# A change to a kernel

A Trainium2 kernel in raw Bass. Each change is traced through the code before it is run; then its result is given, and at the end why.

## The inputs

From the reference program:

~~~python
kernel_name = 'mk_adj_ffn_d1_adj_r2_c386f8'
~~~

The reference program's inputs, by name, type and shape:

~~~text
x: float32 [64, 128, 128]
adj: int32 [64, 128, 128]
L0_gnn_weight: float32 [3, 128, 128]
L0_gnn_w_ih: float32 [384, 128]
L0_gnn_w_hh: float32 [384, 128]
L0_gnn_b_ih: float32 [384]
L0_gnn_b_hh: float32 [384]
L0_ffn_W1: float32 [128, 512]
L0_ffn_b1: float32 [512]
L0_ffn_Wg: float32 [512, 8]
L0_ffn_bg: float32 [8]
L0_ffn_Wd: float32 [8, 512, 128]
L0_ffn_bd: float32 [8, 128]
~~~

## The kernel

This version passes the check below. Parts that the changes do not touch are left out, as marked.

~~~python
import concourse.bass as bass
from concourse import mybir
from contextlib import ExitStack
fp32 = mybir.dt.float32
f32r = mybir.dt.float32r
bf16 = mybir.dt.bfloat16
i32 = mybir.dt.int32
u32 = mybir.dt.uint32
ALU = mybir.AluOpType
ACT = mybir.ActivationFunctionType
AX = mybir.AxisListType
P = 128
GR = 4
NT = GR * P
LAYERS = 3
QUAD = 4
UNITS = QUAD * LAYERS
def build(nc, x, adj, W, w_ih, w_hh, b_ih, b_hh, W1, b1, Wg, bg, Wd, bd, out):
    GRAPHS = x.shape[0]
    GROUPS = GRAPHS // GR
    QUADS = GROUPS // QUAD
# ... lines 22 to 24 left out
    CT = P // KC
    E = Wd.shape[0]
    EPS = 1e-5
    REGION = TOK + P
    ROW = P + 16
    MEAN, RSTD, PROB, TOKEN = P, P + 1, P + 2, P + 3
# ... lines 31 to 46 left out
    with ctx:
        def sb(name, shape, dt=fp32):
            return ctx.enter_context(nc.sbuf_tensor(name, shape, dt))
        def sem(name):
            return ctx.enter_context(nc.semaphore(name))
        ident = sb("ident", [P, P])
        half = sb("half", [P, QUAD * GR])
        before = sb("before", [P, P], bf16)
# ... lines 55 to 69 left out
        xrow = sb("xrow", [P, GRAPHS, ROW])
        xres = xrow[:, :, 0:P]
        adj_i = sb("adj_i", [P, GRAPHS, P], i32)
        A = sb("A", [P, QUAD, NT])
        hT = sb("hT", [P, QUAD, NT])
        hT_hi, hT_lo = sb("hT_hi", [P, QUAD, NT], f32r), sb("hT_lo", [P, QUAD, NT], f32r)
        bands, hn = sb("bands", [P, 2, NT]), sb("hn", [P, 2, NT])
        ag_hi, ag_lo = sb("ag_hi", [P, 2, NT], f32r), sb("ag_lo", [P, 2, NT], f32r)
        r_sb, cand = sb("r_sb", [P, 2, NT]), sb("cand", [P, 2, NT])
        n_sb, diff = sb("n_sb", [P, 2, NT]), sb("diff", [P, 2, NT])
# ... lines 80 to 87 stand in the diff
        sh, mt = (sb(n, [P, 2, GR, E]) for n in ("sh", "mt"))
# ... lines 89 to 95 stand in the diff
        ecap = sb("ecap", [P, E])
        base = sb("base", [P, E])
        iot = sb("iot", [P, GR * E], i32)
        ecap_i = sb("ecap_i", [P, E], i32)
        tri_i = sb("tri_i", [P, E, E], i32)
        tri = sb("tri", [P, E, E])
# ... lines 102 to 115 left out
        HT = adj_f[:, 0:2 * KC * NT].rearrange("p (b k n) -> p b k n", b=2, k=KC)
# ... lines 117 to 124 left out
        LG = (pX, pAG)
        TAB = pF[0:1, P:4 * P]
        hh_in, ih_in, wl_in = sem("hh_in"), sem("ih_in"), sem("wl_in")
        ffn_in = sem("ffn_in")
        padded = sem("padded")
        b_in = sem("b_in")
        x_in, adj_in = [sem("x_in"), sem("x_in_odd")], [sem("adj_in"), sem("adj_in_odd")]
        passed = sem("passed")
        blank_ok = sem("blank_ok")
        c_id, c_msk, c_gp, c_dv = sem("c_id"), sem("c_msk"), sem("c_gp"), sem("c_dv")
        hh_tr, ih_tr, wl_tr, wt_sb, wf_ps = (sem(n) for n in ("hh_tr", "ih_tr", "wl_tr", "wt_sb", "wf_ps"))
        whi_done, wlo_done = sem("whi_done"), sem("wlo_done")
        w1_hi_done, w1_lo_done = sem("w1_hi_done"), sem("w1_lo_done")
        hh_ps, r_ps, z_ps, in_ps, ag_ps, t_ps = (
            sem(n) for n in ("hh_ps", "r_ps", "z_ps", "in_ps", "ag_ps", "t_ps"))
        aghi_ok, r_ok, z_ok, n_ok, hthi_ok, h0_ok, h0hi_ok = (
            sem(n) for n in ("aghi_ok", "r_ok", "z_ok", "n_ok", "hthi_ok", "h0_ok", "h0hi_ok"))
# ... lines 142 to 156 stand in the diff
        e_in, e_xn, e_t, e_xhi, e_xlo, e_w1, e_h, e_y, e_yb, e_yo, e_out = (
            sem("e_" + n) for n in ("in", "xn", "t", "xhi", "xlo", "w1", "h", "y", "yb", "yo", "out"))
        e_home = sem("e_home")
        e_out = [e_out] + [sem(f"e_out{n}") for n in range(1, SETS)]
        e_in = [e_in] + [sem(f"e_in{n}") for n in range(1, RING)]
        def hold(eng, s, value):
            if not isinstance(value, int) or value > 0:
                eng.wait_ge(s, value)
# ... lines 165 to 170 left out
        UN = UNITS * QUADS
        KINDS = {"all": (0, 1, 2), "first": (0,), "later": (1, 2), "inner": (0, 1), "last": (2,)}
        def layer(u):
            return (u % UNITS) // QUAD
        def exists(u):
            return 0 <= u < UN
        def first(u):
            return exists(u) and layer(u) == 0
        def made(kind, u):
            return sum(1 for v in range(u + 1) if layer(v) in KINDS[kind])
        def by_graph(o):
            return o.rearrange("p (s g e) -> p g s e", s=QP, g=GR)
        def banded(u):
            return (u // 2 + 1) * QP * 16
        def group(u):
            return (u // UNITS) * QUAD + u % QUAD
# ... lines 187 to 194 stand in the diff
            return GATE_STATS + (g // QUAD) * UNITS + (g % QUAD) * 2
        FIRST_STEPS = 3
        RETIRE = (6, 12)
        ACT_UNITS = 2
# ... lines 199 to 204 stand in the diff
            return 0 <= s < n
        FFN_LOADS = 16 * (5 + KC)
        def slots(sg):
            return min(GR, SLOTS - sg * GR)
        def cols(sg):
            return slots(sg) * P
# ... lines 211 to 214 left out
        def _(sp):
            xv = x.rearrange("g n c -> n g c")
            av = adj.rearrange("g s t -> s g t")
            def load_x(g):
                sp.dma_start(xres[:, g * GR:(g + 1) * GR, :], xv[:, g * GR:(g + 1) * GR, :]).then_inc(x_in[g % 2], 16)
# ... lines 220 to 242 left out
            for u in range(UN):
# ... lines 244 to 246 left out
                k = u - (2 * UNITS - QUAD)
# ... lines 248 to 287 left out
        def _(pool):
# ... lines 289 to 298 left out
            nc.gpsimd.memset(half[:], -0.5).then_inc(c_gp, 1)
# ... lines 300 to 308 left out
            nc.gpsimd.memset(xrow[:, :, TOKEN + 1:ROW], 0.0).then_inc(g_tok, 1)
            def old_state(u):
                g, b = u % QUAD, u % 2
                hold(pool, n_ok, made("all", u))
                nc.gpsimd.tensor_tensor(diff[:, b, :], hT[:, g, :], n_sb[:, b, :], ALU.subtract).then_inc(diff_ok, 1)
                hold(pool, diff_ok, made("all", u))
                nc.gpsimd.tensor_tensor(diff[:, b, :], z_sb[:, g, :], diff[:, b, :], ALU.mult).then_inc(zd_ok, 1)
            def residual(u):
                hold(pool, hn_ok, u + 1)
# ... lines 318 to 328 stand in the diff
                    state_low(0)
            def state_low(u):
                hold(pool, hthi_ok, made("inner", u))
                nc.gpsimd.tensor_tensor(hT_lo[:, u % QUAD, :], hT[:, u % QUAD, :], hT_hi[:, u % QUAD, :].bitcast(fp32),
                                        ALU.subtract).then_inc(htlo_ok, 1)
# ... lines 334 to 379 stand in the diff
                    pool.wait_ge(g_prob, g + 1)
                    pool.wait_ge(g_pos, g + 1)
                    settle(pool)
                    for j in range(GR):
                        nc.gpsimd.indirect_dma_start(
                            out=sorted_rows, out_offset=bass.IndirectOffsetOnAxis(ap=pos[:, g, j:j + 1], axis=0),
                            in_=xrow[:, g * GR + j, :], in_offset=None).then_inc(g_early if g < EARLY else g_late, 16)
            def step(s):
                if inside(s - 1, SGROUPS):
                    b = (s - 1) % SETS
                    pool.wait_ge(e_home, s)
                    for j in range(slots(s - 1)):
                        pool.wait_ge(e_yo, (s - 1) * GR + j + 1)
                        settle(pool)
                        nc.gpsimd.indirect_dma_start(
# ... lines 395 to 402 stand in the diff
                step_gnn(s)
            for s in range(3, GROUPS + 3):
                gate_step(s)
            for s in range(1, SGROUPS + 1):
                step(s)
                if s in RETIRE:
                    nc.gpsimd.drain()
        @block.tensor
        def _(pe):
# ... lines 412 to 415 left out
            def weight_turned(k, o, done):
                for j in range(3):
                    last = nc.tensor.transpose(o[:, j * P:(j + 1) * P], wraw[:, 3 * k + j, :], ident[:])
                last.then_inc(done, 1)
# ... lines 420 to 422 left out
            def unit_turned(u):
                hold(pe, xn_ok, made("first", u))
                hold(pe, h0_ok, made("first", u - 1))
                for j in range(GR):
                    last = nc.tensor.transpose(by_graph(pT[:])[:, j], xn[:, u % QUAD, j * P:(j + 1) * P],
                                               ident[:].rearrange("p (s e) -> p s e", s=QP))
                last.then_inc(t_ps, 1)
            def neighbours(u):
                if layer(u) == 0:
                    hold(pe, adj_ok, made("first", u))
                    rows_of = xn[:, u % QUAD, :]
# ... lines 434 to 436 left out
                for j in range(GR):
                    c = slice(j * P, (j + 1) * P)
                    last = nc.tensor.matmul(by_graph(pAG[:])[:, j], rows_of[:, c],
                                            A[:, u % QUAD, c].rearrange("p (s e) -> p s e", s=QP), start=True, stop=True)
                last.then_inc(ag_ps, 1)
# ... lines 442 to 462 left out
            def first_sums(s):
                hold(pe, h0hi_ok, made("first", s))
# ... lines 465 to 469 left out
                hold(pe, h0lo_ok, made("first", s))
                for k, o in enumerate((pR, pZ, pGH)):
                    last = nc.tensor.matmul(o[:], whh_hi[:, k * P:(k + 1) * P], hT_lo[:, s, :], start=False, stop=(k == 2))
                last.then_inc(hh_ps, 1)
            def step_gnn(s):
# ... lines 475 to 477 left out
                elif exists(s):
                    if layer(s) == 0:
                        hold(pe, h0hi_ok, made("first", s))
                        hold(pe, h0lo_ok, made("first", s))
# ... lines 482 to 484 left out
                    for k, (o, freed) in enumerate(((pR, r_ok), (pZ, z_ok), (pGH, rhn_ok))):
                        hold(pe, freed, made("all", s - 1))
                        w = slice(k * P, (k + 1) * P)
                        last = three(o[:], whh_hi[:, w], whh_lo[:, w], hT_hi[:, g, :], hT_lo[:, g, :],
                                     start=True, stop=(k == 2))
                    last.then_inc(hh_ps, 1)
                u = s + 1
                if first(u):
# ... lines 493 to 495 left out
                if exists(s):
# ... lines 497 to 504 left out
                    for k, (o, done) in enumerate(((pR, r_ps), (pZ, z_ps), (pGI, in_ps))):
                        if k == 2:
                            hold(pe, cand_ok, made("all", s - 1))
                        w = slice(k * P, (k + 1) * P)
# ... lines 509 to 512 left out
            def turned(g):
                pe.wait_ge(g_xn_act, g + 1)
                if g >= ACT_ROWS:
                    pe.wait_ge(g_xn, g - ACT_ROWS + 1)
                hold(pe, g_xlo, g)
                for j in range(GR):
                    last = nc.tensor.transpose(pT[:, j * P:(j + 1) * P], xn[:, g % 4, j * P:(j + 1) * P], ident[:])
                last.then_inc(g_t, 1)
            HB = (pR, pZ, pGH, pGI)
            def hidden(xb, chunks, done, n=NT):
                for k in chunks:
                    w = slice(k * P, (k + 1) * P)
                    three(HB[k][:, 0:n], w1_hi[:, w], w1_lo[:, w], hT_hi[:, xb, 0:n], hT_lo[:, xb, 0:n],
                          start=True, stop=True).then_inc(done, 1)
            def gate_step(s):
                if inside(s + 1, GROUPS):
                    turned(s + 1)
                if s + 1 == GROUPS:
                    hold(pe, g_xlo, GROUPS)
                    turned_rows(0)
                if s == GROUPS:
                    rows_ready(0)
                    pe.wait_ge(g_h, GROUPS * KC - 2)
                    hidden(0, (0, 1), e_w1)
                    turned_rows(1)
                if inside(s, GROUPS):
# ... lines 539 to 543 left out
                    pe.wait_ge(g_xhi, s + 1)
                    pe.wait_ge(g_xlo, s + 1)
                    hold(pe, g_h, s * KC - 2)
                    hidden(s % 2, (0, 1), g_w1)
                if inside(s - 1, GROUPS):
                    if s == 1:
                        pe.wait_ge(ffn_in, FFN_LOADS)
                    pe.wait_ge(g_h, s * KC)
                    hold(pe, g_lgT, s - 2)
                    for k in range(KC):
                        quarter = HT[:, (s - 1) % 2, k, :].rearrange("p (g q t) -> p q g t", g=GR, q=P // CT)
                        for q in range(P // CT):
                            last = nc.tensor.matmul(LG[(s - 1) % 2][q * CT:(q + 1) * CT, 0:P], wg_sb[:, k, :], quarter[:, q, :, :],
                                                    start=(k == 0), stop=(k == KC - 1), tile_position=(0, q * CT))
                    last.then_inc(g_lg, 1)
                if inside(s, GROUPS):
# ... lines 560 to 562 left out
                    hold(pe, g_h, s * KC)
                    hidden(s % 2, (2, 3), g_w1)
                if s == GROUPS:
                    pe.wait_ge(g_h, GROUPS * KC)
                    hidden(0, (2, 3), e_w1)
                if inside(s - 2, GROUPS):
# ... lines 569 to 577 left out
                    for j in range(1, GR + 1):
                        last = nc.tensor.matmul(pF[:, j * E:(GR + 1) * E], ones[:],
                                                oh[:, b, 0:GR + 1 - j, :].rearrange("p g e -> p (g e)"),
                                                start=False, stop=(j == GR))
                    last.then_inc(g_rk, 1)
                    if s == EARLY + 4:
                        table(1)
            def table(n):
                pe.wait_ge(t_made, n * 3)
                hold(pe, tab_ok, n - 1)
                for k in range(3):
                    last = nc.tensor.matmul(TAB[:, k * P:(k + 1) * P], tab[:, k:k + 1], ident[:],
                                            start=True, stop=True)
                last.then_inc(tab_ps, 1)
# ... lines 592 to 595 left out
            def turned_rows(sg):
                pe.wait_ge(e_xn, sg * GR + slots(sg))
                for j in range(slots(sg)):
                    last = nc.tensor.transpose(pT[:, j * P:(j + 1) * P], xn[:, sg % 2, j * P:(j + 1) * P], ident[:])
                last.then_inc(e_t, 1)
# ... lines 601 to 607 left out
            def expert(sg, j, o, at):
                for k in range(KC):
                    last = nc.tensor.matmul(o, HT[:, sg % 2, k, j * P:(j + 1) * P], wd_sb[:, bass.ds(at + k * P, P)],
                                            start=(k == 0), stop=(k == KC - 1))
                return last
# ... lines 613 to 618 left out
            def step(s):
# ... lines 620 to 628 left out
                if inside(s - 1, SGROUPS):
                    o = (pX, pAG)[(s - 1) % 2]
                    if s - 1 < 2:
                        pe.wait_ge(g_lgT, GROUPS - 1 + (s - 1))
                    pe.wait_ge(e_h, s * KC)
                    if s - 1 < FINE:
                        hold(pe, e_yb, (s - 2) * GR)
                        for j in range(GR):
                            last = expert(s - 1, j, o[:, j * P:(j + 1) * P], at[j])
                        last.then_inc(e_y, GR)
# ... lines 639 to 672 left out
        def _(act):
# ... lines 674 to 688 left out
                                     pGH[:, P:3 * P].rearrange("p (l i j) -> p l j i", l=LAYERS - 1, j=QP),
                                     ACT.Copy).then_inc(wt_sb, 1)
                act.wait_ge(hh_tr, 1)
                nc.scalar.activation(whh_hi[:], pZ[:, 0:3 * P], ACT.Copy).then_inc(whi_done, 1)
                rows_turned_high(0)
            def new_state(u):
# ... lines 695 to 707 stand in the diff
                                                bias=gshift[:, at:at + 1], scale=xrow[:, at, RSTD:PROB])
                if part == 1 or g >= ACT_ROWS:
                    last.then_inc(g_xn_act, 1)
            def rows_turned_high(u):
                hold(act, t_ps, made("first", u))
                nc.scalar.activation(hT_hi[:, u % QUAD, :], pT[:], ACT.Copy).then_inc(h0hi_ok, 1)
            def reset(u):
                hold(act, r_ps, made("all", u))
                nc.scalar.activation(r_sb[:, u % 2, :], pR[:], ACT.Sigmoid, bias=bsum[:, 0:1]).then_inc(r_ok, 1)
            def update(u):
                hold(act, z_ps, made("all", u))
                nc.scalar.activation(z_sb[:, u % QUAD, :], pZ[:], ACT.Sigmoid, bias=bsum[:, 1:2]).then_inc(z_ok, 1)
            def rows_turned(u):
                act.wait_ge(h0lo_ok, made("first", u))
# ... lines 722 to 730 left out
            def first_step(s):
# ... lines 732 to 736 left out
                if u >= ACT_UNITS:
# ... lines 738 to 755 left out
            def step_gnn(s):
# ... lines 757 to 761 left out
                if s >= 3 and first(s + ahead(s)[NORMAL]):
                    normalise(s + ahead(s)[NORMAL])
                if inside(s - GATE_ROWS, 2 * ACT_ROWS):
                    gate_rows((s - GATE_ROWS) // 2, (s - GATE_ROWS) % 2)
                if first(u):
# ... lines 767 to 772 left out
                if first(u):
# ... lines 774 to 780 left out
            def turned_high(g):
                act.wait_ge(g_t, g + 1)
                nc.scalar.activation(hT_hi[:, g % 2, :], pT[:], ACT.Copy).then_inc(g_xhi, 1)
            def gelus(hb, s, chunks, ready, done, n=NT):
                for k in chunks:
                    hold(act, ready, s * KC + k + 1)
                    nc.scalar.activation(HT[:, hb, k, 0:n], HB[k][:, 0:n], ACT.Gelu, bias=b1c[:, k:k + 1]).then_inc(done, 1)
            HB = (pR, pZ, pGH, pGI)
            def gate_step(s):
# ... lines 790 to 796 left out
                if inside(s, GROUPS):
                    hold(act, g_lg, s - 1)
                    gelus(s % 2, s, (0, 1), g_w1, g_h)
# ... lines 800 to 804 left out
                if inside(s - 2, GROUPS):
# ... lines 806 to 808 left out
                    nc.scalar.activation(th[:, b, :, :], sh[:, b, :, :], ACT.Tanh, scale=0.5).then_inc(g_th, 1)
                if inside(s, GROUPS):
                    gelus(s % 2, s, (2, 3), g_w1, g_h)
# ... lines 812 to 832 left out
        def _(dve):
            tt, ts = nc.vector.tensor_tensor, nc.vector.tensor_scalar
            stt, red = nc.vector.scalar_tensor_tensor, nc.vector.tensor_reduce
            nc.vector.memset(blank[:], 0.0).then_inc(blank_ok, 1)
            dve.wait_ge(c_gp, 8)
            def row_stats(u, part):
                dve.wait_ge(x_in[group(u) % 2], (group(u) // 2 + 1) * 16)
                for j in part:
# ... lines 841 to 867 stand in the diff
                           xrow[:, at, RSTD:PROB].to_broadcast([P, P]), ALU.subtract, ALU.mult)
            def turned_low(g):
                dve.wait_ge(g_xhi, g + 1)
                tt(hT_lo[:, g % 2, :], pT[:], hT_hi[:, g % 2, :].bitcast(fp32), ALU.subtract).then_inc(g_xlo, 1)
            def adjacency(u):
                dve.wait_ge(adj_in[group(u) % 2], (group(u) // 2 + 1) * 16)
                ts(A[:, u % QUAD, :].rearrange("p (g n) -> p g n", g=GR),
                   adj_i[:, graph0(u):graph0(u) + GR, :], 0, None, ALU.not_equal).then_inc(adj_ok, 1)
            def first_rows_low(u):
                dve.wait_ge(h0hi_ok, made("first", u))
                tt(hT_lo[:, u % QUAD, :], pT[:], hT_hi[:, u % QUAD, :].bitcast(fp32), ALU.subtract).then_inc(h0lo_ok, 1)
            def fused_low(l):
                dve.wait_ge(whi_done, l + 2)
                tt(wf_lo[:, l, :], WF[l][:, 0:3 * P], wf_hi[:, l, :].bitcast(fp32), ALU.subtract).then_inc(wlo_done, 1)
            def opening():
                row_stats(0, range(GR))
                row_moments(0)
                row_stats(1, range(GR))
                dve.wait_ge(rstd_ok, 1)
                normalise(0, 0)
                normalise(0, 1)
                row_moments(1)
                normalise(0, 2)
                normalise(0, 3).then_inc(xn_ok, 1)
                adjacency(0)
                dve.wait_ge(whi_done, 1)
                tt(whh_lo[:], pZ[:, 0:3 * P], whh_hi[:].bitcast(fp32), ALU.subtract).then_inc(wlo_done, 1)
                normal_rows(1)
                first_rows_low(0)
            def first_step(s):
                neighbours_low(s)
                if s == 0:
                    dve.wait_ge(b_in, 32)
                    tt(bsum[:], bi[:], bh[:], ALU.add).then_inc(c_dv, 1)
                    fused_low(0)
                    row_stats(2, range(GR))
                    row_moments(2)
                    adjacency(1)
                    first_rows_low(1)
                    reset(0)
                    candidate(0)
                    row_stats(3, range(GR))
                if s == 1:
                    adjacency(2)
                    row_moments(3)
                    first_rows_low(2)
                    adjacency(3)
                    reset(1)
                if s == 2:
                    candidate(1)
                    fused_low(1)
                    fused_low(2)
                    first_rows_low(3)
                    state(0)
                    reset(2)
                    candidate(2)
            def neighbours_low(u):
                hold(dve, aghi_ok, made("all", u))
                tt(ag_lo[:, u % 2, :], pAG[:], ag_hi[:, u % 2, :].bitcast(fp32), ALU.subtract).then_inc(aglo_ok, 1)
            def reset(u):
                hold(dve, r_ok, made("all", u))
                stt(cand[:, u % 2, :], pGH[:], bh[:, 2:3], r_sb[:, u % 2, :], ALU.add, ALU.mult).then_inc(rhn_ok, 1)
            def candidate(u):
                hold(dve, in_ps, made("all", u))
                hold(dve, rhn_ok, made("all", u))
                tt(cand[:, u % 2, :], pGI[:], cand[:, u % 2, :], ALU.add).then_inc(cand_ok, 1)
            def state(u):
                hold(dve, zd_ok, made("all", u))
                tt(hT[:, u % QUAD, :], n_sb[:, u % 2, :], diff[:, u % 2, :], ALU.add).then_inc(h_ok, 1)
            def state_rows(u):
                b = u % 2
                dve.wait_ge(band_in[b], banded(u))
                if u >= 2:
                    hold(dve, ag_ps, made("all", u + QUAD - 2) if layer(u - 2) < LAYERS - 1 else 0)
                    hold(dve, x1_ok, made("last", u - 2))
# ... lines 943 to 970 stand in the diff
                if first(measured):
                    row_stats(measured, (2, 3))
                if first(edges):
                    adjacency(edges)
                for g in range(EARLY_STATS):
                    if s == before_gate(g):
                        dve.wait_ge(x1_ok, g + 1)
                        gate_stats(g, 0)
                        gate_stats(g, 1)
                    if s == before_gate(g) + 1:
# ... lines 981 to 989 stand in the diff
                    ts(tri[:], tri_i[:], 0.0, None, ALU.is_ge).then_inc(t_ch, 1)
                if w == 1:
                    dve.wait_ge(w1_hi_done, 1)
                    tt(w1_lo[:], w1raw[:], w1_hi[:].bitcast(fp32), ALU.subtract).then_inc(w1_lo_done, 1)
                if w == 2:
                    nc.vector.tensor_copy(slot[:], slot_i[:]).then_inc(t_ch, 1)
                    ts(ecap[:], ecap_i[:], float(REGION), None, ALU.mult).then_inc(tb, 1)
                    ts(base[:], ecap_i[:], float(REGION), None, ALU.mult).then_inc(tb, 1)
                if w == 5:
                    nc.vector.tensor_copy(xrow[:, :, TOKEN], ids[:]).then_inc(g_tok, 1)
            ROUTE, PLACE, SOFT = 3, 3, 4
            def gate_step(s):
# ... lines 1002 to 1006 left out
                measured = GROUPS - 1
                stat = s == 3
                if stat:
# ... lines 1010 to 1012 left out
                lg = lg4[:, b, :, :]
                if s == 0:
                    gate_measured(GROUPS - 4)
                if route:
                    dve.wait_ge(g_lg, s - 1)
                    nc.vector.transpose(lgT[:, b, :, :].rearrange("p g c -> p (g c)"), LG[b][:, 0:P]).then_inc(g_lgT, 1)
                if route and not place:
                    dve.wait_ge(g_lgT, s - 1)
                    tt(lg, lgT[:, b, :, 0:E], bg_bc[:].unsqueeze(1).to_broadcast([P, GR, E]), ALU.add).then_inc(g_lg4, 1)
                    dve.wait_ge(g_lg4, s - 1)
                    red(mx[:, b, :], lg, AX.X, ALU.max).then_inc(g_dve, 1)
                if s == EARLY + 5:
                    tabled(0, EARLY_SLOTS, 1)
                if place:
                    dve.wait_ge(g_rk, s - 2)
                    tt(rk[:, d, :, :], pF[:, 0:GR * E].rearrange("p (g e) -> p g e", g=GR),
                       base[:].unsqueeze(1).to_broadcast([P, GR, E]), ALU.add).then_inc(g_place, 1)
                if route and place:
                    dve.wait_ge(g_lgT, s - 1)
                    tt(lg, lgT[:, b, :, 0:E], bg_bc[:].unsqueeze(1).to_broadcast([P, GR, E]), ALU.add).then_inc(g_lg4, 1)
                if route and place:
                    dve.wait_ge(g_lg4, s - 1)
                    red(mx[:, b, :], lg, AX.X, ALU.max).then_inc(g_dve, 1)
                if stat:
                    gate_stats(measured, 0)
                if route:
                    dve.wait_ge(g_dve, n + 1)
                    tt(sh[:, b, :, :], lg, mx[:, b, :].unsqueeze(2).to_broadcast([P, GR, E]),
                       ALU.subtract).then_inc(g_sh, 1)
                if place:
                    dve.wait_ge(g_place, m + 1)
                    tt(base[:], pF[:, GR * E:(GR + 1) * E], base[:], ALU.add).then_inc(g_base, 1)
                    tt(rk[:, d, :, :], rk[:, d, :, :], oh[:, d, 0:GR, :], ALU.mult).then_inc(g_place, 1)
                if stat:
                    gate_stats(measured, 1)
                if route:
                    dve.wait_ge(g_sh, s - 1)
                    stt(mt[:, b, :, :], sh[:, b, :, :], 0.0, rev[:], ALU.is_ge, ALU.mult).then_inc(g_dve, 1)
                if place:
                    dve.wait_ge(g_place, m + 2)
                    red(posf[:, d, :], rk[:, d, :, :], AX.X, ALU.add).then_inc(g_place, 1)
                if stat:
                    gate_stats(measured, 2)
# ... lines 1056 to 1058 left out
                if place:
                    dve.wait_ge(g_place, m + 3)
                    nc.vector.tensor_copy(pos[:, s - 3, :], posf[:, d, :]).then_inc(g_pos, 1)
                if stat:
                    gate_stats(measured, 3).then_inc(g_bn, 1)
                if route:
# ... lines 1065 to 1072 stand in the diff
                    split_rows(s + 1 - GROUPS)
                if s == EARLY + 3:
                    full_blocks_placed()
                if s == GROUPS - 2:
                    rows_normal(0)
                if route:
                    dve.wait_ge(g_th, s - 1)
                    ts(den[:, b, :, :], th[:, b, :, :], -1.0, 1.0, ALU.mult, ALU.add).then_inc(g_pdve, 1)
# ... lines 1081 to 1091 stand in the diff
                if route:
                    dve.wait_ge(g_pdve, k + 3)
                    red(ssum[:, b, :], ex[:, b, :, :], AX.X, ALU.add).then_inc(g_pdve, 1)
                if route:
                    dve.wait_ge(g_pdve, k + 4)
                    nc.vector.reciprocal(xrow[:, (s - 2) * GR:(s - 1) * GR, PROB], ssum[:, b, :]).then_inc(g_prob, 1)
# ... lines 1098 to 1101 left out
            def tabled(first, count, nth):
                dve.wait_ge(tab_ps, nth)
                nc.vector.tensor_copy(tables[:, :, first:first + count],
                                      TAB.rearrange("o (k p) -> o k p", k=3)[:, :, 0:count]).then_inc(tab_ok, 1)
            def full_blocks_counted():
                tt(nf[:], base[:], ecap[:], ALU.subtract).then_inc(t_ch, 1)
# ... lines 1108 to 1110 left out
                ts(ni[:], ni[:], 7, None, ALU.arith_shift_right).then_inc(t_ch, 1)
# ... lines 1112 to 1114 left out
                tt(cumt[:], tri[:], nblk[:].unsqueeze(1).to_broadcast([P, E, E]), ALU.mult).then_inc(t_ch, 1)
                ts(skip[:], nblk[:], float(-P), float(REGION), ALU.mult, ALU.add).then_inc(t_ch, 1)
                dve.wait_ge(t_ch, 8)
                red(cum[:], cumt[:], AX.X, ALU.add).then_inc(t_ch, 1)
                dve.wait_ge(t_ch, 9)
                ts(le[:], cum[:], slot[:, 0:1], None, ALU.is_le).then_inc(t_ch, 1)
                tt(room[:], nblk[:], cum[:], ALU.subtract).then_inc(t_ch, 1)
            def full_blocks_placed():
                dve.wait_ge(t_ch, 11)
                red(esum[:], le[:], AX.X, ALU.add).then_inc(t_ch, 1)
                tt(cum[:], le[:], skip[:], ALU.mult).then_inc(t_ch, 1)
                dve.wait_ge(t_ch, 13)
                red(rsum[:], cum[:], AX.X, ALU.add).then_inc(t_ch, 1)
                ts(tab[:, 1:2], esum[:], float(E - 1), float(KC * P), ALU.min, ALU.mult).then_inc(t_made, 1)
                ts(tab[:, 2:3], esum[:], float(E - 1), float(P), ALU.min, ALU.mult).then_inc(t_made, 1)
                dve.wait_ge(t_ch, 14)
                stt(rsum[:], slot[:], float(P), rsum[:], ALU.mult, ALU.add).then_inc(t_ch, 1)
                dve.wait_ge(t_ch, 15)
                ts(tab[:, 0:1], rsum[:], float(E * REGION), None, ALU.min).then_inc(t_made, 1)
                ts(room[:], room[:], float(EARLY_SLOTS), 0.0, ALU.add, ALU.max).then_inc(t_used, 1)
                dve.wait_ge(t_used, 1)
                dve.wait_ge(t_zero, 1)
                tt(used[:, 0:E], room[:], nblk[:], ALU.min).then_inc(t_used, 1)
                dve.wait_ge(t_used, 2)
                tt(shift[:], used[:, 1:E + 1], used[:, 0:E], ALU.subtract).then_inc(t_used, 1)
                ts(first_used[:], used[:, 0:1], float(P), None, ALU.mult).then_inc(t_used, 1)
                dve.wait_ge(t_used, 3)
                ts(shift[:], shift[:], float(P), None, ALU.mult).then_inc(t_used, 1)
            def rest():
                nc.vector.tensor_copy(pad_tab[:], base[0:1, :]).then_inc(t_ends, 1)
                tt(nf[:], base[:], ecap[:], ALU.subtract).then_inc(t_late, 1)
                dve.wait_ge(t_late, 1)
                ts(ni[:], nf[:], float(P - 1), None, ALU.add).then_inc(t_late, 1)
                dve.wait_ge(t_late, 2)
                ts(ni[:], ni[:], 7, None, ALU.arith_shift_right).then_inc(t_late, 1)
# ... lines 1150 to 1152 left out
                tt(nblk[:], nf[:], used[:, 0:E], ALU.subtract).then_inc(t_late, 1)
                dve.wait_ge(t_late, 5)
                tt(cumt[:], tri[:], nblk[:].unsqueeze(1).to_broadcast([P, E, E]), ALU.mult).then_inc(t_late, 1)
                ts(skip[:], nblk[:], float(-P), float(REGION), ALU.mult, ALU.add).then_inc(t_late, 1)
                dve.wait_ge(t_late, 7)
                dve.wait_ge(t_used, 5)
                red(cum[:], cumt[:], AX.X, ALU.add).then_inc(t_late, 1)
                tt(skip[:], skip[:], shift[:], ALU.add).then_inc(t_late, 1)
                dve.wait_ge(t_late, 9)
                ts(le[:], cum[:], slot[:, 0:1], None, ALU.is_le).then_inc(t_late, 1)
                dve.wait_ge(t_late, 10)
                red(esum[:], le[:], AX.X, ALU.add).then_inc(t_late, 1)
                tt(cum[:], le[:], skip[:], ALU.mult).then_inc(t_late, 1)
                dve.wait_ge(t_late, 12)
                red(rsum[:], cum[:], AX.X, ALU.add).then_inc(t_late, 1)
                ts(tab[:, 1:2], esum[:], float(E - 1), float(KC * P), ALU.min, ALU.mult).then_inc(t_made, 1)
                ts(tab[:, 2:3], esum[:], float(E - 1), float(P), ALU.min, ALU.mult).then_inc(t_made, 1)
                dve.wait_ge(t_late, 13)
                stt(rsum[:], slot[:], float(P), rsum[:], ALU.mult, ALU.add).then_inc(t_late, 1)
                dve.wait_ge(t_late, 14)
                ts(tab[:, 0:1], rsum[:], first_used[:, 0:1], float(E * REGION), ALU.add, ALU.min).then_inc(t_made, 1)
            def split_rows(sg):
                n = cols(sg)
                dve.wait_ge(e_xhi, sg + 1)
                tt(hT_lo[:, sg % 2, 0:n], pT[:, 0:n], hT_hi[:, sg % 2, 0:n].bitcast(fp32), ALU.subtract).then_inc(e_xlo, 1)
            def rows_normal(sg):
# ... lines 1179 to 1181 left out
                for j in range(slots(sg)):
                    ts(xn[:, b, j * P:(j + 1) * P], rows[:, r, j, 0:P], rows[:, r, j, MEAN:MEAN + 1],
                       rows[:, r, j, RSTD:RSTD + 1], ALU.subtract, ALU.mult).then_inc(e_xn, 1)
            def step(s):
# ... lines 1186 to 1190 left out
                if inside(s - 1, SGROUPS):
# ... lines 1192 to 1201 left out
                    def product(j, sums):
                        tt(yb[:, b, j, :], sums, bd_bc[:, bass.ds(at[j], P)], ALU.add).then_inc(e_yb, 1)
                    def result(j):
                        dve.wait_ge(e_yb, (s - 1) * GR + j + 1)
                        stt(yo[y][:, j, :], yb[:, b, j, :], rows[:, r, j, PROB:PROB + 1], rows[:, r, j, 0:P],
                            ALU.mult, ALU.add).then_inc(e_yo, 1)
# ... lines 1208 to 1266 left out
~~~

## The check

Each version is built for the chip and then run in the instruction-level simulator with its race detector on. The run must end, and the outputs must be finite and agree with the reference within bounds. A version can fail by a data race, a semaphore race, a deadlock, NaN or inf, wrong values, a read of memory that it has not written, or a refusal by the build. The simulator fills memory that was never written with NaN and refuses most reads of bytes that still belong to an earlier tile. The race detector takes semaphore waits and drains, with what follows from them, as order. Queue order serves between TensorE's matmuls and transposes, except in the row-tile case below; on another engine it does not order a compute instruction's write after an earlier compute instruction's read, whatever the distance. It also counts as data races, when nothing orders them, two engines on one PSUM bank and 32-partition quadrant, reads included; two matmuls from different row tiles of one tiling mode into one bank and quadrant; and two Pool instructions in which different Q7 cores both read or both write the same 16 partitions, the cores being counted from each operand's start partition. A wait on an engine's compute instruction covers its earlier compute instructions. Most reads of SBUF or PSUM bytes last written under another tensor's name are refused, padding included.

## Change 1, to the kernel above

~~~diff
--- before.py
+++ after.py
@@ -80,8 +80,9 @@
         z_sb = sb("z_sb", [P, QUAD, NT])
         xn = sb("xn", [P, QUAD, NT])
         stats = sb("stats", [P, QUAD, GR, 6])
-        mv = sb("mv", [P, QUAD, GR, 2])
-        shift_by = sb("shift_by", [P, QUAD, GR])
+        mean, rstd, shift_by = (sb(n, [P, QUAD, GR]) for n in ("mean", "rstd", "shift_by"))
+        gap, spread = sb("gap", [P, QUAD, GR]), sb("spread", [P, QUAD, GR])
+        ggap, gspread = sb("ggap", [P, QUAD, GR]), sb("gspread", [P, QUAD, GR])
         ids = sb("ids", [P, GRAPHS], i32)
         lgT = sb("lgT", [P, 2, GR, CT])
         lg4 = sb("lg4", [P, 2, GR, E])
@@ -89,7 +90,7 @@
         oh = sb("oh", [P, 2, GR + 1, E], bf16)
         th, num, den, ex, rk = (sb(n, [P, 2, GR, E]) for n in ("th", "num", "den", "ex", "rk"))
         gshift = sb("gshift", [P, GRAPHS])
-        gstats = sb("gstats", [P, 2, GR, 6])
+        gstats = sb("gstats", [P, QUAD, GR, 6])
         mx, mv8, ssum, posf = (sb(n, [P, 2, GR]) for n in ("mx", "mv8", "ssum", "posf"))
         pos = sb("pos", [P, GROUPS, GR], u32)
         rev = sb("rev", [P, GR, E])
@@ -142,15 +143,15 @@
         aglo_ok, h_ok, h0lo_ok, rhn_ok, cand_ok, x1_ok, adj_ok = (
             sem(n) for n in ("aglo_ok", "h_ok", "h0lo_ok", "rhn_ok", "cand_ok", "x1_ok", "adj_ok"))
         band_in, hn_ok = [sem("band_in"), sem("band_in_odd")], sem("hn_ok")
-        bn_ok, mv_ok, var_ok, rstd_ok, xn_ok, shift_ok = (
-            sem(n) for n in ("bn_ok", "mv_ok", "var_ok", "rstd_ok", "xn_ok", "shift_ok"))
+        bn_ok, gap_ok, mean_ok, var_ok, rstd_ok, xn_ok, shift_ok = (
+            sem(n) for n in ("bn_ok", "gap_ok", "mean_ok", "var_ok", "rstd_ok", "xn_ok", "shift_ok"))
         diff_ok, zd_ok, htlo_ok = (sem(n) for n in ("diff_ok", "zd_ok", "htlo_ok"))
-        g_bn, g_mv, g_rstd, g_xn, g_t, g_xhi, g_xlo, g_w1, g_h, g_lg, g_lgT = (
-            sem("g_" + n) for n in ("bn", "mv", "rstd", "xn", "t", "xhi", "xlo", "w1", "h", "lg", "lgT"))
+        g_bn, g_gap, g_mean, g_var, g_rstd, g_xn, g_t, g_xhi, g_xlo, g_w1, g_h, g_lg, g_lgT = (
+            sem("g_" + n) for n in ("bn", "gap", "mean", "var", "rstd", "xn", "t", "xhi", "xlo", "w1", "h", "lg", "lgT"))
         g_dve, g_sh, g_oh, g_th, g_rk, g_prob, g_pos, g_out, g_pdve, g_place, g_base = (
             sem("g_" + n) for n in ("dve", "sh", "oh", "th", "rk", "prob", "pos", "out", "pdve", "place", "base"))
         g_xn_act, g_shift = sem("g_xn_act"), sem("g_shift")
-        g_tok, g_nw, g_lg4 = sem("g_tok"), sem("g_nw"), sem("g_lg4")
+        g_tok, g_lg4 = sem("g_tok"), sem("g_lg4")
         g_early, g_late = g_out, sem("g_out_late")
         tb, t_ch, tab_ps, tab_ok, pad_ok = sem("tb"), sem("t_ch"), sem("tab_ps"), sem("tab_ok"), sem("pad_ok")
         t_made, t_ends, t_zero, t_used, t_late = (sem("t_" + n) for n in ("made", "ends", "zero", "used", "late"))
@@ -187,8 +188,12 @@
         def graph0(u):
             return group(u) * GR
         def ahead(s):
-            return (3, 3, 2, 3) if s < 3 else (9, 8, 5, 2)
-        STATS, SCALE, NORMAL, EDGES = range(4)
+            return (3, 2, 3) if s < 3 else (9, 5, 2)
+        STATS, NORMAL, EDGES = range(3)
+        SINGLES = 4
+        def scaled(u):
+            n = made("first", u)
+            return n if n <= SINGLES else SINGLES + (n - SINGLES + 1) // 2
         EARLY_STATS = GROUPS - QUAD
         GATE_STATS = 3 + UNITS
         def before_gate(g):
@@ -199,6 +204,15 @@
         FIRST_LOADS = GROUPS // 2
         FFN_WEIGHTS = UN - 9
         GATE_ROWS = UN - 7
+        def pair(s):
+            n = s + ahead(s)[STATS] - 1
+            return n if s > 3 and first(n) and n % 2 == 1 else None
+        def pair_of(n):
+            return slice(n % QUAD - 1, n % QUAD + 1)
+        def batch(s):
+            return s // UNITS - 2 if s in (2 * UNITS, 3 * UNITS, 4 * UNITS) else None
+        def gate_part(n):
+            return slice(n * QUAD * GR, (n + 1) * QUAD * GR)
         def landed(n, ways):
             return (n // ways + 1) * (GR * 16)
         def inside(s, n):
@@ -318,11 +332,22 @@
                 gx = xres[:, graph0(u):graph0(u) + GR, :].rearrange("p g (i j) -> p g i j", j=QP)
                 nc.gpsimd.tensor_tensor(gx, gx, hn[:, u % 2, :].rearrange("p (g j i) -> p g i j", g=GR, j=QP),
                                         ALU.add).then_inc(x1_ok, 1)
+            def row_power(n, units):
+                pool.wait_ge(var_ok, scaled(n))
+                var = rstd[:, units, :]
+                nc.gpsimd.tensor_tensor(var, var, half[:].rearrange("p (q g) -> p q g", q=QUAD)[:, units, :],
+                                        ALU.pow).then_inc(rstd_ok, 1)
+            def single(n):
+                row_power(n, slice(n, n + 1))
+            def gate_power(n):
+                pool.wait_ge(g_var, n + 1)
+                var = xrow[:, gate_part(n), RSTD]
+                nc.gpsimd.tensor_tensor(var, var, half[:], ALU.pow).then_inc(g_rstd, 1)
             def first_step(s):
                 if s == 0:
-                    row_scale(2)
+                    single(2)
                 if s == 1:
-                    row_scale(3)
+                    single(3)
                     old_state(0)
                 if s == 2:
                     old_state(1)
@@ -334,46 +359,21 @@
             def step_gnn(s):
                 if exists(s - 1):
                     old_state(s - 1)
-                u = s + ahead(s)[SCALE]
-                if first(u):
-                    row_scale(u)
+                n = pair(s)
+                if n:
+                    row_power(n, pair_of(n))
+                if batch(s) is not None:
+                    gate_power(batch(s))
                 u = s - 2
                 if exists(u) and layer(u) < LAYERS - 1:
                     state_low(u)
                 u = s - 3
                 if exists(u) and layer(u) == LAYERS - 1:
                     residual(u)
-                if s in (2 * UNITS, 3 * UNITS, 4 * UNITS):
-                    row_scales(s // UNITS - 2)
-            def row_scale(u):
-                var = mv[:, u % QUAD, :, 1]
-                hold(pool, mv_ok, made("first", u))
-                nc.gpsimd.tensor_scalar(var, var, EPS, None, ALU.add).then_inc(var_ok, 1)
-                if u >= ACT_UNITS:
-                    nc.gpsimd.tensor_scalar(shift_by[:, u % QUAD, :], mv[:, u % QUAD, :, 0], -1.0, None,
-                                            ALU.mult).then_inc(shift_ok, 1)
-                hold(pool, var_ok, made("first", u))
-                nc.gpsimd.tensor_tensor(var, var, half[:, 0:GR], ALU.pow).then_inc(rstd_ok, 1)
-                if u >= ACT_UNITS:
-                    pool.wait_ge(shift_ok, 2 * (made("first", u) - ACT_UNITS) - 1)
-                    pool.wait_ge(rstd_ok, made("first", u))
-                    nc.gpsimd.tensor_tensor(shift_by[:, u % QUAD, :], shift_by[:, u % QUAD, :], var,
-                                            ALU.mult).then_inc(shift_ok, 1)
-            def row_scales(batch):
-                var = xrow[:, batch * QUAD * GR:(batch + 1) * QUAD * GR, RSTD]
-                pool.wait_ge(g_mv, (batch + 1) * QUAD)
-                nc.gpsimd.tensor_scalar(var, var, EPS, None, ALU.add).then_inc(g_nw, 1)
-                pool.wait_ge(g_nw, batch + 1)
-                nc.gpsimd.tensor_tensor(var, var, half[:], ALU.pow).then_inc(g_rstd, 1)
-                which = slice(batch * QUAD * GR, (batch + 1) * QUAD * GR)
-                nc.gpsimd.tensor_scalar(gshift[:, which], xrow[:, which, MEAN], -1.0, None, ALU.mult).then_inc(g_shift, 1)
-                pool.wait_ge(g_rstd, batch + 1)
-                pool.wait_ge(g_shift, 2 * batch + 1)
-                nc.gpsimd.tensor_tensor(gshift[:, which], gshift[:, which], var, ALU.mult).then_inc(g_shift, 1)
             def gate_step(s):
                 g = s - 3
                 if s == 4:
-                    row_scales(QUADS - 1)
+                    gate_power(QUADS - 1)
                 if inside(g, GROUPS):
                     if g == 0:
                         pool.wait_ge(g_tok, 2)
@@ -395,8 +395,8 @@
                             out=h_out, out_offset=bass.IndirectOffsetOnAxis(
                                 ap=home[:, s - 1, j:j + 1], axis=0),
                             in_=yo[b][:, j, :], in_offset=None, bounds_check=TOK - 1, oob_is_err=False).then_inc(e_out[b], 16)
-            row_scale(0)
-            row_scale(1)
+            single(0)
+            single(1)
             for s in range(FIRST_STEPS):
                 first_step(s)
             for s in range(FIRST_STEPS, UN + 3):
@@ -695,13 +695,13 @@
                 hold(act, cand_ok, made("all", u))
                 nc.scalar.activation(n_sb[:, u % 2, :], cand[:, u % 2, :], ACT.Tanh, bias=bi[:, 2:3]).then_inc(n_ok, 1)
             def normalise(u):
-                act.wait_ge(shift_ok, 2 * (made("first", u) - ACT_UNITS))
+                act.wait_ge(shift_ok, scaled(u))
                 for j in range(GR):
                     last = nc.scalar.activation(xn[:, u % QUAD, j * P:(j + 1) * P], xres[:, graph0(u) + j, :], ACT.Identity,
-                                                bias=shift_by[:, u % QUAD, j:j + 1], scale=mv[:, u % QUAD, j, 1:2])
+                                                bias=shift_by[:, u % QUAD, j:j + 1], scale=rstd[:, u % QUAD, j:j + 1])
                 last.then_inc(xn_ok, 1)
             def gate_rows(g, part):
-                act.wait_ge(g_shift, 2 * (g // QUAD + 1))
+                act.wait_ge(g_shift, g // QUAD + 1)
                 for j in (2 * part, 2 * part + 1):
                     at = g * GR + j
                     last = nc.scalar.activation(xn[:, g % 4, j * P:(j + 1) * P], xres[:, at, :], ACT.Identity,
@@ -841,27 +841,61 @@
                     last = nc.vector.bn_stats(stats[:, u % QUAD, j, :], xres[:, graph0(u) + j, :])
                 if part[-1] == GR - 1:
                     last.then_inc(bn_ok, 1)
-            def row_moments(u):
-                dve.wait_ge(bn_ok, made("first", u))
-                for j in range(GR):
-                    last = nc.vector.bn_aggr(mv[:, u % QUAD, j, :], stats[:, u % QUAD, j, :])
-                last.then_inc(mv_ok, 1)
+            def row_gaps(n, units):
+                st = stats[:, units, :, :]
+                dve.wait_ge(bn_ok, made("first", n))
+                tt(gap[:, units, :], st[:, :, :, 1], st[:, :, :, 4], ALU.subtract).then_inc(gap_ok, 1)
+                tt(rstd[:, units, :], st[:, :, :, 2], st[:, :, :, 5], ALU.add).then_inc(gap_ok, 1)
+            def row_means(n, units):
+                dve.wait_ge(gap_ok, 2 * scaled(n) - 1)
+                stt(mean[:, units, :], gap[:, units, :], -0.5, stats[:, units, :, 1], ALU.mult, ALU.add).then_inc(mean_ok, 1)
+                stt(spread[:, units, :], gap[:, units, :], 0.25, gap[:, units, :], ALU.mult, ALU.mult).then_inc(mean_ok, 1)
+                dve.wait_ge(gap_ok, 2 * scaled(n))
+                ts(rstd[:, units, :], rstd[:, units, :], 1.0 / P, EPS, ALU.mult, ALU.add).then_inc(mean_ok, 1)
+            def row_variances(n, units):
+                dve.wait_ge(mean_ok, 3 * scaled(n))
+                tt(rstd[:, units, :], rstd[:, units, :], spread[:, units, :], ALU.add).then_inc(var_ok, 1)
+            def row_shifts(n, units):
+                dve.wait_ge(rstd_ok, scaled(n))
+                stt(shift_by[:, units, :], mean[:, units, :], -1.0, rstd[:, units, :], ALU.mult, ALU.mult).then_inc(shift_ok, 1)
+            def row_moments(n):
+                units = slice(n % QUAD, n % QUAD + 1)
+                row_gaps(n, units)
+                row_means(n, units)
+                row_variances(n, units)
             def normalise(u, j):
-                return stt(xn[:, u % QUAD, j * P:(j + 1) * P], xres[:, graph0(u) + j, :], mv[:, u % QUAD, j, 0:1],
-                           mv[:, u % QUAD, j, 1:2].to_broadcast([P, P]), ALU.subtract, ALU.mult)
+                return stt(xn[:, u % QUAD, j * P:(j + 1) * P], xres[:, graph0(u) + j, :], mean[:, u % QUAD, j:j + 1],
+                           rstd[:, u % QUAD, j:j + 1].to_broadcast([P, P]), ALU.subtract, ALU.mult)
             def gate_stats(g, j):
-                return nc.vector.bn_stats(gstats[:, g % 2, j, :], xres[:, g * GR + j, :])
+                return nc.vector.bn_stats(gstats[:, g % QUAD, j, :], xres[:, g * GR + j, :])
             def gate_measured(g):
                 dve.wait_ge(x1_ok, g + 1)
                 for j in range(GR):
                     last = gate_stats(g, j)
                 last.then_inc(g_bn, 1)
-                gate_moments(g)
-            def gate_moments(g):
-                dve.wait_ge(g_bn, g + 1)
-                for j in range(GR):
-                    last = nc.vector.bn_aggr(xrow[:, g * GR + j, MEAN:PROB], gstats[:, g % 2, j, :])
-                last.then_inc(g_mv, 1)
+            def flat(t):
+                return t[:].rearrange("p q g -> p (q g)")
+            def gate_gaps(n):
+                st = gstats[:].rearrange("p q g k -> p (q g) k")
+                dve.wait_ge(g_bn, (n + 1) * QUAD)
+                tt(flat(ggap), st[:, :, 1], st[:, :, 4], ALU.subtract).then_inc(g_gap, 1)
+                tt(xrow[:, gate_part(n), RSTD], st[:, :, 2], st[:, :, 5], ALU.add).then_inc(g_gap, 1)
+            def gate_means(n):
+                st = gstats[:].rearrange("p q g k -> p (q g) k")
+                dve.wait_ge(g_gap, 2 * n + 1)
+                stt(xrow[:, gate_part(n), MEAN], flat(ggap), -0.5, st[:, :, 1], ALU.mult, ALU.add).then_inc(g_mean, 1)
+                stt(flat(gspread), flat(ggap), 0.25, flat(ggap), ALU.mult, ALU.mult).then_inc(g_mean, 1)
+                var = xrow[:, gate_part(n), RSTD]
+                dve.wait_ge(g_gap, 2 * n + 2)
+                ts(var, var, 1.0 / P, EPS, ALU.mult, ALU.add).then_inc(g_mean, 1)
+            def gate_variances(n):
+                var = xrow[:, gate_part(n), RSTD]
+                dve.wait_ge(g_mean, 3 * n + 3)
+                tt(var, var, flat(gspread), ALU.add).then_inc(g_var, 1)
+            def gate_shifts(n):
+                which = gate_part(n)
+                dve.wait_ge(g_rstd, n + 1)
+                stt(gshift[:, which], xrow[:, which, MEAN], -1.0, xrow[:, which, RSTD], ALU.mult, ALU.mult).then_inc(g_shift, 1)
             def gate_normal(g, j):
                 at = g * GR + j
                 return stt(xn[:, g % 4, j * P:(j + 1) * P], xres[:, at, :], xrow[:, at, MEAN:RSTD],
@@ -943,28 +977,43 @@
                 nc.vector.transpose(hn[:, b, :].rearrange("p (g j e) -> p j g e", g=GR, j=QP),
                                     bands[:, b, :].rearrange("p (j g e) -> p j g e", g=GR, j=QP)).then_inc(hn_ok, 1)
             def normal_rows(u):
-                dve.wait_ge(rstd_ok, made("first", u))
+                dve.wait_ge(rstd_ok, scaled(u))
                 for j in range(GR):
                     last = normalise(u, j)
                 last.then_inc(xn_ok, 1)
             def step_gnn(s):
                 look = ahead(s)
                 measured, edges = s + look[STATS], s + look[EDGES]
+                n, m = pair(s), batch(s)
                 if exists(s):
                     neighbours_low(s)
+                if n:
+                    row_gaps(n, pair_of(n))
+                if m is not None:
+                    gate_gaps(m)
                 if exists(s - 2):
                     state(s - 2)
+                if n:
+                    row_means(n, pair_of(n))
+                if m is not None:
+                    gate_means(m)
                 if exists(s - 3):
                     state_rows(s - 3)
+                if n:
+                    row_variances(n, pair_of(n))
+                if m is not None:
+                    gate_variances(m)
                 if first(measured):
                     row_stats(measured, (0, 1))
-                if s > 3 and first(measured - 1):
-                    row_moments(measured - 1)
                 between(s)
                 if first(s + 1):
                     first_rows_low(s + 1)
                 if s + 1 == UN:
                     turned_low(0)
+                if pair(s - 1):
+                    row_shifts(pair(s - 1), pair_of(pair(s - 1)))
+                if batch(s - 1) is not None:
+                    gate_shifts(batch(s - 1))
                 if exists(s):
                     reset(s)
                     candidate(s)
@@ -981,9 +1030,6 @@
                         gate_stats(g, 2)
                         gate_stats(g, 3).then_inc(g_bn, 1)
             def between(s):
-                for g in range(EARLY_STATS):
-                    if s == before_gate(g) + (4, 3, 3, 2)[g % QUAD]:
-                        gate_moments(g)
                 w = s - FFN_WEIGHTS
                 if w == 0:
                     nc.vector.tensor_copy(rev[:].rearrange("p g e -> p (g e)"), iot[:]).then_inc(tb, 1)
@@ -1065,8 +1111,10 @@
                     dve.wait_ge(g_dve, n + 3)
                     tt(oh[:, b, 0:GR, :], mt[:, b, :, :], mv8[:, b, :].unsqueeze(2).to_broadcast([P, GR, E]),
                        ALU.is_equal).then_inc(g_oh, 1)
+                if s == 6:
+                    gate_shifts(QUADS - 1)
                 if stat:
-                    gate_moments(measured)
+                    gate_gaps(QUADS - 1)
                 if turn:
                     turned_low(s + 1)
                 if s + 1 in (GROUPS, GROUPS + 1):
@@ -1081,11 +1129,15 @@
                 if norm:
                     dve.wait_ge(g_rstd, (s + 3) // QUAD + 1)
                     gate_normal(s + 3, 2)
+                if stat:
+                    gate_means(QUADS - 1)
                 if route:
                     dve.wait_ge(g_pdve, k + 1)
                     nc.vector.reciprocal(num[:, b, :, :], den[:, b, :, :]).then_inc(g_pdve, 1)
                 if norm:
                     gate_normal(s + 3, 3).then_inc(g_xn, 1)
+                if stat:
+                    gate_variances(QUADS - 1)
                 if route:
                     dve.wait_ge(g_pdve, k + 2)
                     stt(ex[:, b, :, :], th[:, b, :, :], 1.0, num[:, b, :, :], ALU.add, ALU.mult).then_inc(g_pdve, 1)
~~~

### Trace

**Step 1. The diff, hunk by hunk.**
- SBUF: `mv` goes; `mean`, `rstd`, `gap`, `spread`, `ggap`, `gspread` arrive as [P, 4, 4] fp32. `gstats` grows from 2 to QUAD slots.
- Semaphores: `mv_ok`, `g_mv`, `g_nw` go; `gap_ok`, `mean_ok`, `g_gap`, `g_mean`, `g_var` arrive.
- Helpers: `ahead` loses SCALE; `scaled`, `pair`, `pair_of`, `batch`, `gate_part` are new.
- Pool: `row_scale`/`row_scales` become `row_power`/`single`/`gate_power`, which do only the power.
- ACT: `normalise` waits `shift_ok` for `scaled(u)` and scales by `rstd`; `gate_rows` waits `g_shift` for `g // QUAD + 1`.
- DVE: `bn_aggr` is replaced by gaps, means, variances and shifts, spread over `opening`, `first_step`, `step_gnn` and gate step 3, with the gate shift at gate step 6.

**Step 2. Constants.** The batches run at s = 24, 36, 48 (n = 0, 1, 2), and `gate_power(QUADS - 1)` does the last. That fits QUADS = 4, GROUPS = 16, UN = 48. First-layer units are 0-3, 12-15, 24-27, 36-39. `pair(s)` with lookahead 9 gives n = s + 8, odd and first: n = 13, 15, 25, 27, 37, 39 at s = 5, 7, 17, 19, 29, 31. `scaled` gives 1, 2, 3, 4 for units 0-3, then 5 for 12 and 13, 6 for 14 and 15, and 10 for 38 and 39.

**Step 3. Are the statistics present when a pair reads them?** `row_stats(13, (2, 3))` runs in step 4 and brings `bn_ok` to 6. `row_gaps(13, 0:2)` in step 5 waits for `made("first", 13)` = 6. For 15, step 6 measures and step 7 waits for 8. These counts match.

**Step 4. Gap, mean and variance counts.** Each `row_gaps` adds 2 to `gap_ok`, each `row_means` adds 3 to `mean_ok`, each `row_variances` adds 1 to `var_ok`. Unit 0 waits for 1 and 2, then 3. Pair 13 is the fifth call: waits 9, 10, 15, and Pool waits `var_ok` 5. Calls by then are four singles (`row_moments(0..3)`) plus the pair, so these waits are met. `stats` is rewritten for unit 12 only after `row_variances(0)` waited for `mean_ok` 3, which covers the reads by `row_means(0)`.

**Step 5. Is `rstd` of slots 0:2 free at step 5?** DVE's `normalise` for units 0 and 1 read it, then `xn_ok` leads to the PE transposes, `t_ps`, ACT's `h0hi_ok`, and DVE's own wait in `first_rows_low`. That chain closes the write after read.

**Step 6. Who raises `shift_ok`?** Before the change Pool did so inside `row_scale`, twice for each u >= ACT_UNITS: `shift_by[...] = -mean`, then times `var`. Both lines are removed. `row_power` increments only `rstd_ok`. The new producer is DVE's `row_shifts`, one increment per call. The name is new, so every call must be an added line. The only call is `row_shifts(pair(s - 1), pair_of(pair(s - 1)))` in `step_gnn`. `row_moments` ends with `row_variances`; it contains no shift. `opening` and `first_step` on DVE are printed whole and unchanged, and neither calls it. Can singles 2 and 3 receive a shift by any route? None is left: Pool's `single(2)` and `single(3)` are just the power.

**Step 7. The first consumer.** ACT's `normalise(u)` waits `shift_ok` >= `scaled(u)`. For u = 2 that is 3, with `shift_ok` at 0. The exact ACT call in `first_step` is left out; only `if u >= ACT_UNITS:` is shown. Who else could provide the rows of unit 2? DVE's `opening` normalises 0 and 1, and its `first_step` has no `normal_rows(2)`. Pool has no normalisation. `unit_turned(2)` on PE waits `xn_ok` >= 3, while DVE supplies 2. So ACT has to supply it, through the shift wait. DVE at first step s = 1 stands in `first_rows_low(2)` on `h0hi_ok` >= 3, which ACT raises after PE's `t_ps`. DVE reaches its first `row_shifts` in `step_gnn(6)`. That makes a ring: ACT waits for DVE, PE for ACT, DVE for ACT.

**Step 8. Does the result rest on the omitted ACT lines?** The printed line `if s >= 3 and first(s + ahead(s)[NORMAL]): normalise(...)` is independent of them. At s = 7, u = 12 and the wait is for 5. DVE's shift at step 6 brings the count to 1, the one in step 8 to 2, and the third call comes in step 18. ACT stops at step 7, and DVE cannot get to step 18, since `reset`, `neighbours_low` and others wait for ACT's `r_ok` and `aghi_ok`. All six calls together only bring `shift_ok` to 6, whereas unit 38 needs 10. The count is short by the four singles throughout, and no schedule mends it.

**Step 9. The gate side.** Batch 0 needs `g_bn` 4, and `gate_gaps(0)` runs at s = 24; `gate_shifts` comes one step later and adds one per batch, matching `g // QUAD + 1`. The last batch gets its gaps, means and variances at gate step 3, is powered by Pool at gate step 4, and shifted at 6. For `g_gap` the waits 2n+1 and 2n+2 match, and so does `g_mean` at 3n+3. Nothing else stalls here on counts.

**Step 10. Legality.** The new DVE operations take SBUF views of fp32 with at most three free dimensions, all starting at partition 0, with immediates as scalars. Pool's `pow` was already in use and touches SBUF only. SBUF growth is a few hundred bytes and the total is not on the page. Semaphores rise by two; the Trainium skill (overview) gives 256 per NeuronCore. No refusal shows.

**Step 11. Weighing.** No race shows ahead of the stall: the traced operands up to first step 1 are covered by waits. `shift_by` of units 2 and 3 is never written, but its reader is held behind the wait, so an unwritten read should not surface first. The forecast is a hang: ACT waits for `shift_ok` values that no instruction will deliver, already at unit 2 and in any case at unit 12.

Verdict before the run: it deadlocks (chance of passing: 2 in 100).

### Result

The version deadlocked.

~~~text
DeadlockException: Deadlock detected!
simulate(): machine quiescent with 33 timeline(s) still parked — deadlock:
  core 0 I-1589: parked on SemWait { wait: SyncWait { sync_type: semaphore, id: 134, ant_name: Some("n_ok"), wait_mode: sem_ge_imm, wait_value: Some(1), wait_reg: None }, receive_overhead_ns: 35 }
  core 0 I-2609: parked on SemWait { wait: SyncWait { sync_type: semaphore, id: 153, ant_name: Some("xn_ok"), wait_mode: sem_ge_imm, wait_value: Some(3), wait_reg: None }, receive_overhead_ns: 12 }
  core 0 I-7859: parked on SemWait { wait: SyncWait { sync_type: semaphore, id: 154, ant_name: Some("shift_ok"), wait_mode: sem_ge_imm, wait_value: Some(3), wait_reg: None }, receive_overhead_ns: 8 }
[cut]
~~~

## Trying a fix

Steps 6 and 7 found this: I-7859, likely ACT's `normalise(2)`, waits for `shift_ok` 3; I-2609, likely PE's `unit_turned(2)`, for `xn_ok` 3; I-1589, likely Pool's `old_state(0)`, for `n_ok` 1. Units 2 and 3 need DVE shifts, and `normalise` a count without the unshifted singles 0 and 1.

~~~diff
--- before.py
+++ after.py
@@ -696,5 +696,5 @@
                 nc.scalar.activation(n_sb[:, u % 2, :], cand[:, u % 2, :], ACT.Tanh, bias=bi[:, 2:3]).then_inc(n_ok, 1)
             def normalise(u):
-                act.wait_ge(shift_ok, scaled(u))
+                act.wait_ge(shift_ok, scaled(u) - ACT_UNITS)
                 for j in range(GR):
                     last = nc.scalar.activation(xn[:, u % QUAD, j * P:(j + 1) * P], xres[:, graph0(u) + j, :], ACT.Identity,
@@ -937,4 +937,5 @@
                     row_stats(2, range(GR))
                     row_moments(2)
+                    row_shifts(2, slice(2, 3))
                     adjacency(1)
                     first_rows_low(1)
@@ -945,4 +946,5 @@
                     adjacency(2)
                     row_moments(3)
+                    row_shifts(3, slice(3, 4))
                     first_rows_low(2)
                     adjacency(3)
~~~

Units 2 and 3 now wait for counts 1 and 2, pair 12/13 for 3, and pair 38/39 for 8, which equals two singles plus six pairs. Each new call waits only for Pool's `single`, which precedes `old_state(0)`, and stands before DVE's `reset` and `first_rows_low(2)`. The `h0hi_ok` chain covers later rewrites of `mean` and `shift_by`. The risk is a later fault, in the gate batches, that the hang hid; a pass is likely. Chance of passing: 87 in 100.

The patched version passed the check.

The pass, on the simulator and not on a chip, confirms that DVE's two added shifts and the wait for `scaled(u) - ACT_UNITS` cure the fault: the values are written and counted. DVE now waits for Pool's `single(2)` before `adjacency(1)` and for `single(3)` before `first_rows_low(2)`. Shifting units 0 and 1 in `opening` too, with the wait left at `scaled(u)`, would also make the counts meet, but that was not run. No hunk ran alone.

## Why change 1 failed

The rule comes from the code: a wait for at least a count passes only once the increments add up to that count, and what the reader relies on that wait for must be written by the instructions that the wait covers. Before the change Pool's `row_scale` raised `shift_ok` twice for every unit from `ACT_UNITS` on, and the wait subtracted `ACT_UNITS` before doubling, so the totals met. A chip would hang too, since the Trainium skill on debugging hangs names unsatisfiable semaphore waits as a cause.

The trace in hindsight. The forecast was right. Step 6 decided it by listing every call of `row_shifts`, and step 7 named the wait at which the run stopped. Step 8 adds that six calls reach 6 while unit 38 needs 10, which recounts correctly. Step 7's placing of DVE in `first_rows_low(2)` rests partly on ACT's `first_step`, whose lines are left out, and the printed part of the message does not list DVE's wait. It fits, though: if I-1589 is Pool's `old_state(0)`, Pool has passed `single(3)`, which needs DVE's `row_moments(3)` just before `first_rows_low(2)`. The result settles the doubt whether ACT normalises unit 2 in those lines: it does, and before `n_ok` reaches 1. The patched version's pass agrees with step 9, which found no count short on the gate side.

To carry over. When a change moves a semaphore's increments or alters the count that a wait asks for, list every call of each producer, the unrolled opening steps included, and compare the running total with each wait's value, starting from the first unit.
